# A change to a kernel

A Trainium2 kernel in raw Bass. Each change is traced through the code before it is run; then its result is given, and at the end why.

## The inputs

The reference program's inputs, by name, type and shape:

~~~text
L0_attn_x: float32 [4, 1024, 256]
L0_attn_conv_w: float32 [256, 1, 4]
L0_attn_conv_b: float32 [256]
L0_attn_Win: float32 [256, 80]
L0_attn_b_in: float32 [80]
L0_attn_Wout: float32 [16, 256]
L0_attn_b_out: float32 [256]
L0_attn_A_log: float32 [16]
L0_ffn_gate_w: float32 [8, 256]
L0_ffn_gate_b: float32 [8]
L0_ffn_w1: float32 [8, 256, 1024]
L0_ffn_b1: float32 [8, 1024]
L0_ffn_w2: float32 [8, 1024, 256]
L0_ffn_b2: float32 [8, 256]
L1_attn_a: float32 [64, 64]
L1_attn_b: float32 [64, 64]
L1_attn_c: float32 [64, 64]
L1_ffn_w_gate: float32 [704, 256]
L1_ffn_w_up: float32 [704, 256]
L1_ffn_w_down: float32 [256, 704]
~~~

## The kernel

This version passes the check below. Parts that the changes do not touch are left out, as marked.

~~~python
from contextlib import ExitStack
import concourse.bass as bass
from concourse import mybir
F32 = mybir.dt.float32
I32 = mybir.dt.int32
U32 = mybir.dt.uint32
ALU = mybir.AluOpType
ACT = mybir.ActivationFunctionType
AX_X = mybir.AxisListType.X
P = 128
B, L, D = 4, 1024, 256
TB = L // P
NT = B * TB
KT = D // P
LN_EPS = 1e-5
# ... lines 16 to 22 stand in the diff
SLOT_TILES = 2 * NT + E - 1
TAB = SLOT_TILES + 2
DUMMY = NT * P
XRING = 6
ROUNDS = SLOT_TILES // XRING
NK, KD = 64, 64
# ... lines 29 to 31 left out
LO_GROUPS = 8
LO_ACT = 4
PAIRS = NK // 2
# ... lines 35 to 53 left out
def build(nc, x, conv_w, conv_b, Win, b_in, Wout, b_out, A_log, gate_w, gate_b, w1, b1, w2, b2,
          ka, kb, kc, w_gate, w_up, w_down, out):
    ctx = ExitStack()
    with ctx:
        def sb(name, shape, dt=F32):
            return ctx.enter_context(nc.sbuf_tensor(name, shape, dt))
        def sem(name):
            return ctx.enter_context(nc.semaphore(name))
# ... lines 62 to 68 left out
        x_tiles = x.rearrange("b (j p) d -> p (b j) d", p=P)
# ... lines 70 to 74 left out
        W1_CUR = 2 * KT * H
        RAW = 2 * FT * D + KT * FI
        O_AT = W1_CUR + RAW + 2 * PAIRS * KD
        assert VROWS * (KD + 1) <= RAW + 2 * PAIRS * KD
        W1 = sb("W1", [P, O_AT + PAIRS * P])
        W2 = sb("W2", [P, E * HT * D])
        R = sb("R", [P, R_SIZE])
        X = sb("X", [P, NT, D])
        ident = sb("ident", [P, P])
        iota = sb("iota", [P, P])
# ... lines 85 to 93 left out
        b1T = sb("b1T", [P, E * HT])
# ... lines 95 to 98 left out
        def carve(region, at, *shape):
            n = 1
            for s in shape:
                n *= s
            v = region[:, at[0]:at[0] + n]
            at[0] += n
            if len(shape) > 1:
                names = "abcdef"[:len(shape)]
                v = v.rearrange("p (" + " ".join(names) + ") -> p " + " ".join(names),
                                **dict(zip(names, shape)))
            return v
        at = [0]
        Xf = X[:, :, :].rearrange("p i d -> p (i d)")
        xg = [carve(Xf, at, D + E) for _ in range(XRING)]
        xgT = [carve(Xf, at, KT, P) for _ in range(2)]
        hT = [carve(Xf, at, HT, P) for _ in range(2)]
        y_out = [carve(Xf, at, D) for _ in range(2)]
# ... lines 116 to 119 left out
        wq_scale, wq_inv = [kk[:, k * (FI // FB):(k + 1) * (FI // FB)] for k in range(2)]
# ... lines 121 to 130 stand in the diff
        scanC = carve(R, at, L)
        winr = carve(R, at, KT, 5 * NS)
        w96 = carve(R, at, KT, WIDE)
        cw = carve(R, at, KT, TAPS)
        cb = carve(R, at, KT)
        b_cols = carve(R, at, 5)
        b_rows = carve(R, at, 3)
        at_bias = carve(R, at, 1)
        alog = carve(R, at, 1)
        a_exp = carve(R, at, 1)
        a_neg = carve(R, at, 1)
# ... lines 142 to 144 left out
        h_half = carve(R, at, 1)
        a_mask = carve(R, at, 1).bitcast(I32)
        woG = carve(R, at, P)
        woT = carve(R, at, KT, 2 * NS)
        gwr = carve(R, at, D)
        gwT = carve(R, at, KT, 2 * NS)
# ... lines 151 to 153 left out
        lg = x1T.rearrange("p i k n -> p (i k n)")
# ... lines 155 to 159 left out
        zero_rows = carve(R, at, D)
# ... lines 161 to 166 stand in the diff
        r_oh12 = R[:, at[0] - 6 * NT * E:at[0] - 4 * NT * E]
# ... lines 168 to 173 left out
        r_first = carve(R, at, E)
        r_tok = carve(R, at, NT)
        r_reset = carve(R, at, E, NT)
        r_ones = carve(R, at, P)
        r_e = carve(R, at, 4, E)
        r_dummy = carve(R, at, 1)
        r_tf = carve(R, at, 2, TAB)
        r_nlo = carve(R, at, 2, NT)
        r_ntok = carve(R, at, NT)
# ... lines 183 to 192 left out
        woB = V_first[:, :, :].rearrange("p h n -> p (h n)")[:, 0:B * D]
        X4 = X[:, :, :].rearrange("p (b j) d -> p b j d", j=TB)
        T0 = R[:, 0:NK * P].rearrange("p (h n) -> p h n", h=NK)
        at = [0]
        G = carve(W1, at, NK, KD)
        assert at[0] <= W1_CUR
        at = [W1_CUR]
        vw = carve(W1, at, VROWS, KD + 1)
        at = [W1_CUR]
# ... lines 202 to 205 left out
        at = [W1_CUR]
# ... lines 207 to 222 left out
        at = [0]
# ... lines 224 to 227 left out
        psum = [ctx.enter_context(nc.psum_tensor(f"bank{k}", [P, 2, 512], F32)) for k in range(4)]
        w1_cur = [W1[:, k * KT * H:(k + 1) * KT * H].rearrange("p (k n) -> p k n", k=KT) for k in range(2)]
        def bank(k):
            return psum[k // 2][:, k % 2, :]
        def step_rows(v, j):
            return v.rearrange("p (b j) -> p j b", j=TB)[:, j, :]
        S = {}
        def s(name):
            if name not in S:
                S[name] = sem(name)
            return S[name]
        block = ctx.enter_context(nc.Block())
        ACT_CREDITS = ("hT_ready", "hT_ready")
        PE_CREDITS = ("y_done", "y_done", "down_done")
# ... lines 242 to 250 stand in the diff
                sp.dma_start(b_cols[own, 0:1], b_in[0:NS].rearrange("(n a) -> n a", a=1), allow_slow_non_contiguous=True
                             ).then_inc(s("cols_in"), 16)
                for k in range(2):
# ... lines 254 to 264 stand in the diff
            sp.dma_start(gbr, gate_b.rearrange("(a n) -> a n", a=1).broadcast_to([P, E])).then_inc(s("late_in"), 16)
            sp.dma_start(b1r[0:E * HT, :], b1.rearrange("e (q p) -> (e q) p", p=P)).then_inc(s("late_in"), 16)
            sp.wait_ge(s("rows_zero"), 1)
            sp.dma_start(x1_rows[DUMMY:DUMMY + P, 0:D], zero_rows).then_inc(s("x1_stored"), 16)
# ... lines 269 to 278 stand in the diff
            for j in range(TB):
                sp.wait_ge(s("x1_ready"), j + 1)
# ... lines 281 to 283 left out
            sp.dma_start(B2, b2.rearrange("(a e) n -> a (e n)", a=1).broadcast_to([P, E * D])).then_inc(s("b2_in"), 16)
            sp.wait_ge(s("probs_ready"), 1)
            sp.dma_start(p1_tiles, r_p.rearrange("p (t e) -> p t e", e=E), allow_slow_non_contiguous=True).then_inc(s("p1_stored"), 16)
# ... lines 287 to 374 left out
            with sp.Fori(0, NT) as i:
                sp.wait_ge(s("rows_done"), i + 1)
                sp.dma_start(out_tiles[:, bass.ds(i, 1), :], X[:, bass.ds(i, 1), :]).then_inc(s("stored"), 16)
            sp.wait_ge(s("stored"), 16 * NT)
        @block.gpsimd
        def _(pool):
            pool.sem_inc(s("y_free"), 2)
            nc.gpsimd.memset(ident[:, :], 0.0).then_inc(s("pool_step"), 1)
            pool.wait_ge(s("pool_step"), 1)
            nc.gpsimd.affine_select(out=ident[:, :], in_=ident[:, :], compare_op=ALU.not_equal, fill=1.0, base=0,
                                    pattern=[[-1, P]], channel_multiplier=1).then_inc(s("ident_ready"), 1)
            nc.gpsimd.memset(gwT, 0.0).then_inc(s("w96_clear"), 1)
            nc.gpsimd.memset(w96, 0.0).then_inc(s("w96_clear"), 1)
            nc.gpsimd.memset(kones, 1.0).then_inc(s("w96_clear"), 1)
            nc.gpsimd.memset(b_cols, 0.0).then_inc(s("rows_clear"), 1)
            nc.gpsimd.memset(alog, -200.0).then_inc(s("rows_clear"), 1)
            nc.gpsimd.memset(woB, 0.0).then_inc(s("rows_clear"), 1)
# ... lines 392 to 398 stand in the diff
            nc.gpsimd.iota(iota[:, :], pattern=[[1, P]], base=0, channel_multiplier=0,
                           allow_small_or_imprecise_dtypes=True).then_inc(s("pool_consts"), 1)
            nc.gpsimd.memset(neghalf[:, :], -0.5).then_inc(s("pool_consts"), 1)
            nc.gpsimd.memset(h_half, 0.0).then_inc(s("pool_consts"), 1)
# ... lines 403 to 405 left out
            def roots(g, var, done, own):
                pool.wait_ge(s(var), g + 1)
                r, m = own(rstd), own(minus)
                nc.gpsimd.tensor_tensor(r, own(ve), neghalf[:, :], ALU.pow).then_inc(s(var + "_pow"), 1)
                pool.wait_ge(s(var + "_pow"), 2 * g + 1)
# ... lines 411 to 430 stand in the diff
                pool.wait_ge(s("gather_copied"), own)
# ... lines 432 to 471 left out
            def link(ins):
                steps["n"] += 1
                ins.then_inc(s("pool_link"), 1)
                pool.wait_ge(s("pool_link"), steps["base"] + steps["n"])
# ... lines 476 to 532 left out
        def _(act):
            for name in ACT_CREDITS:
                act.sem_inc(s(name), 1)
            act.dma_start(cw, conv_w.rearrange("(k p) o t -> p k (o t)", p=P)).then_inc(s("consts_in"), 16)
# ... lines 537 to 602 stand in the diff
            def ln_apply(g, root, done, tiles):
                act.wait_ge(s(root), g + 1)
                for j in tiles:
# ... lines 606 to 619 stand in the diff
            act.wait_ge(s("places_ready"), 1)
            def place_hots(g):
                if g >= LO_GROUPS:
                    act.wait_ge(s("hot_used"), HG * (g - LO_GROUPS + 1))
                own = lo_group[g % LO_GROUPS]
                for u in range(HG):
                    i, c = u // 2, u % 2
                    nc.scalar.activation(own[:, i, c, :], iota[:, :], ACT.Square,
                                         bias=r_nlo[:, c, 2 * g + i:2 * g + i + 1]).then_inc(s("act_square"), 1)
# ... lines 629 to 633 left out
            for g in range(UNITS // HG):
# ... lines 635 to 637 left out
                for i in range(2):
                    nc.scalar.activation(hi_group[g][:, i, :, :], hi_group[g][:, i, :, :], ACT.Copy,
                                         scale=r_tok[:, 2 * g + i:2 * g + i + 1]).then_inc(s("hot_ready"), 1)
# ... lines 641 to 658 left out
            def scale(t, q):
                e = expert(t)
                act.wait_ge(s("y_biased"), t + 2)
                nc.scalar.activation(y_out[q % 2], y_out[q % 2], ACT.Copy,
                                     scale=xg[q][:, bass.ds(D + e, 1)]).then_inc(s("y_ready"), 1)
# ... lines 664 to 761 left out
        def _(pe):
# ... lines 763 to 780 stand in the diff
                nc.tensor.matmul(bank(7)[:, P:P + 1], kones[0:NK, :], ksum[0:NK, 3:4], start=True, stop=True).then_inc(s("kmean_done"), 1)
                pe.wait_ge(s("gw_centred"), 1)
# ... lines 783 to 801 stand in the diff
                    last = nc.tensor.transpose(bank(0)[:, at_:at_ + 2 * NS], woB[0:2 * NS, k * P:(k + 1) * P], ident[0:2 * NS, 0:2 * NS])
                last.then_inc(s("gate_parts"), 1)
            def parts_product():
                pe.wait_ge(s("woT_ready"), 1)
                for b in range(B):
                    for k in range(KT):
# ... lines 808 to 844 stand in the diff
                nc.tensor.matmul(psum[j % 3][:, 0, :].rearrange("p (b d) -> p b d", d=D), ident[:, :], X4[:, 0:2, j, :],
                                 start=False, stop=True).then_inc(s("y1_done"), 1)
            def logits_scan(h):
# ... lines 848 to 872 stand in the diff
                mine = g % LO_ACT == LO_ACT - 1
# ... lines 874 to 1108 left out
        def _(dve):
            for name in DVE_CREDITS:
                dve.sem_inc(s(name), 1)
            chain, scope = [0], {"sem": "dve_step", "base": 0}
            def link(ins):
# ... lines 1114 to 1120 stand in the diff
            link(V.tensor_scalar(ksum[0:E, 4:5], ksum[0:E, 4:5], 1.0 / D, None, ALU.mult))
# ... lines 1122 to 1128 left out
            dve.wait_ge(s("kmean_done"), 1)
# ... lines 1130 to 1135 stand in the diff
            dve.wait_ge(s("w96_clear"), 3)
            dve.wait_ge(s("win_in"), 16 * KT)
            pair = winr[:, :, NS:].rearrange("p k (g n e) -> p k g n e", g=2, e=2)
            wide = w96.rearrange("p k (g n) -> p k g n", g=3)
            V.tensor_copy(wide[:, :, 0, 0:NS], winr[:, :, 0:NS])
            for k in range(KT):
# ... lines 1142 to 1164 stand in the diff
            link(V.tensor_tensor(b_rows[:, 2:3], b_cols[:, 3:4], b_cols[:, 4:5], ALU.add))
            link(V.tensor_scalar(b_rows[:, 1:3], b_rows[:, 1:3], 0.5, None, ALU.mult))
            V.tensor_tensor(b_rows[:, 2:3], b_rows[:, 2:3], at_bias, ALU.add).then_inc(s("rows_bias"), 1)
            dve.wait_ge(s("a_exp"), 1)
            V.tensor_scalar(a_neg, a_exp, -1.0, None, ALU.mult)
            V.tensor_scalar(a_small, a_exp, A_EPS, None, ALU.is_lt)
# ... lines 1171 to 1211 stand in the diff
                link(last)
                for n, i in enumerate(tiles):
                    last = V.bn_aggr(mv[:, i, :], stats[:, n, :])
                link(last)
                V.tensor_scalar(own(ve), own(mv[:, :, 1]), LN_EPS, None, ALU.add).then_inc(s(done), 1)
            def ln1_in(j):
                dve.wait_ge(s("y1_done"), j + 1)
                V.tensor_tensor(X4[:, 2:4, j, :], X4[:, 2:4, j, :], psum[j % 3][:, 1, :].rearrange("p (b d) -> p b d", d=D), ALU.add
                                ).then_inc(s("y1_read"), 1)
                summed = [psum[j % 3][:, 0, D * b:D * (b + 1)] for b in range(2)]
                for n in range(2):
                    V.bn_stats(stats[:, n, :], summed[n])
                dve.wait_ge(s("y1_read"), j + 1)
                for n in range(2, 4):
                    last = V.bn_stats(stats[:, n, :], X4[:, n, j, :])
                link(last)
                for n in range(4):
# ... lines 1229 to 1243 stand in the diff
            for b in range(B):
                last = V.tensor_tensor(bje(r_p)[:, b], raw[:, b], rstd[:, b * TB:(b + 1) * TB].unsqueeze(2).broadcast_to([P, TB, E]), ALU.mult)
# ... lines 1246 to 1250 left out
            link(V.scalar_tensor_tensor(out=te(r_exc), in0=te(r_p), scalar=0.0, in1=be(r_first), op0=ALU.is_equal, op1=ALU.mult))
# ... lines 1252 to 1263 left out
            V.tensor_tensor_scan(r_exc, r_reset.rearrange("p e t -> p (e t)"), r_p2, 0.0, ALU.mult, ALU.add).then_inc(s("picked"), 1)
# ... lines 1265 to 1269 left out
            dve.wait_ge(s("ranks_done"), 1)
            link(V.tensor_scalar(r_e[:, 0, :], bank(1)[:, 0:E], 1.0 / P, (P - 1.0) / P - (P - 1.0) / (2 * P), ALU.mult, ALU.add))
            link(V.tensor_scalar(r_e[:, 0, :], r_e[:, 0, :], RINT, RINT, ALU.add, ALU.subtract))
# ... lines 1273 to 1278 stand in the diff
            link(V.tensor_reduce(r_s.rearrange("p c t -> p (c t)"), r_prod.rearrange("p (t e) -> p t e", e=E), AX_X, ALU.add))
# ... lines 1280 to 1286 left out
            def expert_of(e):
                dve.wait_ge(s("expert_step"), e)
                if e == 0:
                    V.tensor_scalar(r_tx[:, 0, :], iota[:, 0:TAB], r_e[:, 1, 0:1], None, ALU.is_ge).then_inc(s("expert_step"), 1)
# ... lines 1291 to 1337 left out
            def quantize(dst, src, n, w):
# ... lines 1339 to 1351 left out
                link(V.tensor_tensor(ww, ww, mm, ALU.subtract))
# ... lines 1353 to 1359 stand in the diff
                    taps(t)
# ... lines 1361 to 1370 left out
            def ln2_in(g):
                dve.wait_ge(s(f"x_in{g}"), 32)
# ... lines 1373 to 1385 left out
            def add_conv(n, lo, hi, parts=((0, 0), (0, 1), (1, 0), (1, 1))):
                for a, par in parts:
                    own = xs[:, n, par, a][:, lo:hi]
# ... lines 1389 to 1449 left out
            def h_product(i, k):
# ... lines 1451 to 1454 left out
                halves = lambda v: v.rearrange("p (a n) -> p a n", a=2)
# ... lines 1456 to 1533 left out
def kernel(**inputs):
# ... lines 1535 to 1539 left out
    for name in _INS:
        a = np.ascontiguousarray(inputs[name])
        arrays[f"in_{name}"] = a
        args.append(nc.dram_tensor(f"in_{name}", a.shape, mybir.dt.from_np(a.dtype), kind="ExternalInput").ap())
    for i, (shape, dtype) in enumerate(_OUTS):
        args.append(nc.dram_tensor(f"out_{i}", shape, mybir.dt.from_np(np.dtype(dtype)), kind="ExternalOutput").ap())
# ... lines 1546 to 1548 left out
~~~

## The check

Each version is built for the chip and then run in the instruction-level simulator with its race detector on. The run must end, and the outputs must be finite and agree with the reference within bounds. A version can fail by a data race, a semaphore race, a deadlock, NaN or inf, wrong values, a read of memory that it has not written, or a refusal by the build. The simulator fills memory that was never written with NaN and refuses most reads of bytes that still belong to an earlier tile.

## Change 1, to the kernel above

~~~diff
--- before.py
+++ after.py
@@ -16,7 +16,8 @@
 NS = 16
 TAPS = 4
 WIDE = 6 * NS
-XC = 3
+HL = L // 2
+EDGE = TAPS - 2
 E = 8
 H = 1024
 HT = H // P
@@ -121,10 +122,12 @@
         assert at[0] <= NT * D
         at = [0]
         xT = carve(W2, at, B, KT, L + 4)
-        xc = carve(W2, at, XC, KT, L)
-        assert at[0] <= E * HT * D
-        at = [B * KT * (L + 4)]
-        s_u, s_v, s_q, s_y = [carve(W2, at, L) for _ in range(4)]
+        xc = [carve(W2, at, KT, L) for _ in range(B - 1)]
+        xc.append(carve(W1, [O_AT], KT, L))
+        at = [0]
+        s_u, s_v, s_q, s_y = [carve(W1, at, L) for _ in range(4)]
+        assert at[0] <= W1_CUR
+        at = [B * KT * (L + 4) + (B - 1) * KT * L]
         assert at[0] <= E * HT * D
         at = [0]
         scanA = carve(R, at, L)
@@ -161,6 +164,7 @@
         before = carve(R, at, P)
         shared = at[0]
         rowD, rowB, rowC = [carve(R, at, L) for _ in range(3)]
+        edge = rowD[0:B, 0:EDGE * D]
         assert at[0] <= R_SIZE
         at = [shared]
         r_p, r_t, r_oh1, r_oh2, r_p2, r_M, r_exc, r_slot = [carve(R, at, NT * E) for _ in range(8)]
@@ -242,9 +246,10 @@
         DVE_CREDITS = ("y_biased", "v_step")
         @block.sync
         def _(sp):
-            sp.dma_start(X[:, 0:4, :], x_tiles[:, 0:4, :]).then_inc(s("x_in0"), 16)
-            for g in range(1, NT // 4):
-                sp.dma_start(X[:, 4 * g:4 * g + 4, :], x_tiles[:, 4 * g:4 * g + 4, :]).then_inc(s(f"x_in{g}"), 16)
+            for h in range(2):
+                for b in range(B):
+                    g = 2 * b + h
+                    sp.dma_start(X[:, 4 * g:4 * g + 4, :], x_tiles[:, 4 * g:4 * g + 4, :]).then_inc(s(f"x_in{g}"), 16)
             sp.wait_ge(s("rows_clear"), 3)
             for b in range(B):
                 own = slice(32 * b, 32 * b + NS)
@@ -254,11 +259,13 @@
                     sp.dma_start(b_cols[own, 1 + 2 * k:3 + 2 * k],
                                  b_in[NS + 2 * NS * k:NS + 2 * NS * (k + 1)].rearrange("(n e) -> n e", e=2),
                                  allow_slow_non_contiguous=True).then_inc(s("cols_in"), 16)
-                sp.dma_start(alog[own, :], A_log.rearrange("(n a) -> n a", a=1), allow_slow_non_contiguous=True
+            for b in range(B):
+                sp.dma_start(alog[32 * b:32 * b + NS, :], A_log.rearrange("(n a) -> n a", a=1), allow_slow_non_contiguous=True
                              ).then_inc(s("cols_in"), 16)
-                sp.dma_start(woB[own, D * b:D * (b + 1)], Wout).then_inc(s("cols_in"), 16)
+            for b in range(B):
+                sp.dma_start(woB[32 * b:32 * b + NS, D * b:D * (b + 1)], Wout).then_inc(s("late_in"), 16)
                 sp.dma_start(woB[32 * b + NS:32 * b + NS + 1, D * b:D * (b + 1)],
-                             b_out.rearrange("(a n) -> a n", a=1)).then_inc(s("cols_in"), 16)
+                             b_out.rearrange("(a n) -> a n", a=1)).then_inc(s("late_in"), 16)
             sp.dma_start(vw[NK:P, 0, 1:], kb).then_inc(s("late_in"), 16)
             for k in range(2):
                 sp.dma_start(kac[k * NK:(k + 1) * NK, 1, :], kc).then_inc(s("late_in"), 16)
@@ -269,10 +276,10 @@
             sp.dma_start(x1_rows[DUMMY:DUMMY + P, D:D + E], zero_rows[:, 0:E]).then_inc(s("x1_stored"), 16)
             sp.dma_start(x2_rows[DUMMY:DUMMY + P, :], zero_rows).then_inc(s("x1_stored"), 16)
             sp.dma_start(k_rows[:, 0:P], zero_rows[0:NK, 0:P]).then_inc(s("k_stored"), 16)
-            sp.wait_ge(s("late_in"), 16 * 5)
+            sp.wait_ge(s("late_in"), 16 * (5 + 2 * B))
             sp.dma_start(o_rows[:, 0:KD], kac[0:NK, 1, :]).then_inc(s("k_stored"), 16)
             sp.wait_ge(s("scanC_ready"), 2)
-            sp.wait_ge(s("logits_x"), B)
+            sp.wait_ge(s("logits_x"), 2 * B)
             for e in range(E):
                 sp.dma_start(W2[:, e * HT * D:(e + 1) * HT * D].rearrange("p (k n) -> p k n", k=HT),
                              w2[e].rearrange("(k p) n -> p k n", p=P)).then_inc(s("w2_in"), 16)
@@ -392,7 +399,8 @@
             nc.gpsimd.memset(before, 0.0).then_inc(s("pool_step"), 1)
             nc.gpsimd.memset(xT[:, :, :, 0:1], 0.0).then_inc(s("padded"), 1)
             nc.gpsimd.memset(xT[:, :, :, L + 1:L + 4], 0.0).then_inc(s("padded"), 1)
-            nc.gpsimd.memset(xc[:, :, :, L - 1:L], 0.0).then_inc(s("padded"), 1)
+            for b in range(B):
+                nc.gpsimd.memset(xc[b][:, :, L - 1:L], 0.0).then_inc(s("padded"), 1)
             pool.wait_ge(s("pool_step"), 2)
             nc.gpsimd.affine_select(out=before, in_=before, compare_op=ALU.is_gt, fill=-1.0, base=0,
                                     pattern=[[1, P]], channel_multiplier=-1).then_inc(s("pool_consts"), 1)
@@ -411,20 +419,21 @@
                 nc.gpsimd.tensor_tensor(m, r, own(mv[:, :, 0]), ALU.mult).then_inc(s(var + "_pow"), 1)
                 pool.wait_ge(s(var + "_pow"), 2 * g + 2)
                 nc.gpsimd.tensor_scalar(m, m, -1.0, None, ALU.mult).then_inc(s(done), 1)
-            pool.wait_ge(s("scanC_ready"), 2)
-            nc.gpsimd.iota(r_first, pattern=[[-1, E]], base=E, channel_multiplier=0,
-                           allow_small_or_imprecise_dtypes=True).then_inc(s("route_consts"), 1)
-            nc.gpsimd.iota(r_tok, pattern=[[P, NT]], base=1, channel_multiplier=1,
-                           allow_small_or_imprecise_dtypes=True).then_inc(s("route_consts"), 1)
-            nc.gpsimd.iota(r_ntok, pattern=[[-P, NT]], base=-1, channel_multiplier=-1,
-                           allow_small_or_imprecise_dtypes=True).then_inc(s("route_consts"), 1)
-            nc.gpsimd.iota(r_dummy, pattern=[[0, 1]], base=DUMMY + 1, channel_multiplier=1,
-                           allow_small_or_imprecise_dtypes=True).then_inc(s("route_consts"), 1)
-            nc.gpsimd.memset(r_ones, 1.0).then_inc(s("route_consts"), 1)
-            nc.gpsimd.memset(r_reset, 1.0).then_inc(s("pool_step"), 1)
-            pool.wait_ge(s("pool_step"), 3)
-            nc.gpsimd.memset(r_reset[:, :, 0:1], 0.0).then_inc(s("route_consts"), 1)
             for g in range(NT // 4):
+                if g == 3:
+                    pool.wait_ge(s("scanC_ready"), 2)
+                    nc.gpsimd.iota(r_first, pattern=[[-1, E]], base=E, channel_multiplier=0,
+                                   allow_small_or_imprecise_dtypes=True).then_inc(s("route_consts"), 1)
+                    nc.gpsimd.iota(r_tok, pattern=[[P, NT]], base=1, channel_multiplier=1,
+                                   allow_small_or_imprecise_dtypes=True).then_inc(s("route_consts"), 1)
+                    nc.gpsimd.iota(r_ntok, pattern=[[-P, NT]], base=-1, channel_multiplier=-1,
+                                   allow_small_or_imprecise_dtypes=True).then_inc(s("route_consts"), 1)
+                    nc.gpsimd.iota(r_dummy, pattern=[[0, 1]], base=DUMMY + 1, channel_multiplier=1,
+                                   allow_small_or_imprecise_dtypes=True).then_inc(s("route_consts"), 1)
+                    nc.gpsimd.memset(r_ones, 1.0).then_inc(s("route_consts"), 1)
+                    nc.gpsimd.memset(r_reset, 1.0).then_inc(s("pool_step"), 1)
+                    pool.wait_ge(s("pool_step"), 3)
+                    nc.gpsimd.memset(r_reset[:, :, 0:1], 0.0).then_inc(s("route_consts"), 1)
                 roots(g, "ln1_var", "ln1_root", lambda v: step_rows(v, g))
             def gather(t, k, own):
                 nc.gpsimd.tensor_copy(gather_ids[k][:, :], table_id[:, bass.ds(t, 1)]).then_inc(s("gather_copied"), 1)
@@ -537,66 +546,76 @@
             act.dma_start(cb, conv_b.rearrange("(k p) -> p k", p=P), allow_slow_non_contiguous=True).then_inc(s("consts_in"), 16)
             for k in range(2):
                 act.dma_start(kar[k * NK:(k + 1) * NK, :], ka).then_inc(s("consts_in"), 16)
+            act.dma_start(edge, x[:, HL:HL + EDGE, :].rearrange("b r d -> b (r d)")).then_inc(s("consts_in"), 16)
             act.dma_start(gwr[0:E, :], gate_w).then_inc(s("gw_in"), 16)
             for k in range(KT):
                 act.dma_start(winr[:, k, :], Win[k * P:(k + 1) * P, :]).then_inc(s("win_in"), 16)
-            def x_cols_in(b):
-                for jj in range(TB // 2):
-                    act.wait_ge(s("x_transposed"), b * (TB // 2) + jj + 1)
-                    nc.scalar.copy(xT[:, b, :, 1 + 256 * jj:257 + 256 * jj],
-                                   bank(jj % 2).rearrange("p (k n) -> p k n", k=KT)).then_inc(s("xT_ready"), 1)
-            def first_taps(b):
-                if b == 0:
-                    act.wait_ge(s("consts_in"), 16 * 4)
-                    act.wait_ge(s("padded"), 3)
-                act.wait_ge(s("xT_ready"), (b + 1) * (TB // 2))
-                if b >= XC:
-                    act.wait_ge(s("proj_done"), b - XC + 1)
+            def x_cols_in(u):
+                h, b = u // B, u % B
+                for p in range(2):
+                    act.wait_ge(s("x_transposed"), 2 * u + p + 1)
+                    skip = EDGE if h and p == 0 else 0
+                    lo = 1 + HL * h + 2 * P * p
+                    nc.scalar.copy(xT[:, b, :, lo + skip:lo + 2 * P],
+                                   bank(p).rearrange("p (k n) -> p k n", k=KT)[:, :, skip:]).then_inc(s("xT_ready"), 1)
+            def first_taps(u):
+                h, b = u // B, u % B
+                if u == 0:
+                    act.wait_ge(s("consts_in"), 16 * 5)
+                    act.wait_ge(s("padded"), 2 + B)
+                act.wait_ge(s("xT_ready"), 2 * u + 2)
                 for k in range(KT):
-                    nc.scalar.activation(xc[:, b % XC, k, 0:L - 1], xT[:, b, k, 0:L - 1], ACT.Identity, bias=cb[:, k:k + 1],
-                                         scale=cw[:, k, 0:1]).then_inc(s("first_tap"), 1)
-            def rows_in(b, kind, row):
-                nc.scalar.activation(row[32 * b:32 * b + 2 * NS, :],
-                                     psum[1 + b % 2].rearrange("p a n -> p (a n)")[2 * NS * kind:2 * NS * (kind + 1), :],
-                                     ACT.Identity, bias=b_rows[2 * NS * kind:2 * NS * (kind + 1), kind:kind + 1]
-                                     ).then_inc(s("rows_in"), 1)
-            x_cols_in(0)
-            first_taps(0)
-            x_cols_in(1)
-            first_taps(1)
-            x_cols_in(2)
-            first_taps(2)
-            act.wait_ge(s("cols_in"), 16 * 6 * B)
-            nc.scalar.activation(a_exp, alog, ACT.Exp).then_inc(s("a_exp"), 1)
-            act.wait_ge(s("rows_bias"), 1)
-            x_cols_in(3)
-            first_taps(3)
-            for b in range(B):
-                act.wait_ge(s("proj_done"), b + 1)
-                rows_in(b, 0, rowD)
-                if b < B - 1:
-                    rows_in(b, 1, rowB)
-                if b < XC - 1:
-                    rows_in(b, 2, rowC)
-                if b == XC - 1:
-                    act.wait_ge(s("gate_parts"), 1)
-                    nc.scalar.copy(b1T[:, :], bank(0)[:, 0:E * HT])
-                    nc.scalar.copy(woT.rearrange("p k n -> p (k n)"), bank(0)[:, E * HT:E * HT + 4 * NS]).then_inc(s("woT_ready"), 1)
-            halves = [slice(h * (L // 2), (h + 1) * (L // 2)) for h in range(2)]
-            for h, own in enumerate(halves):
+                    nc.scalar.activation(xc[b][:, k, HL * h:HL * h + HL - h], xT[:, b, k, HL * h:HL * h + HL - h], ACT.Identity,
+                                         bias=cb[:, k:k + 1], scale=cw[:, k, 0:1]).then_inc(s("first_tap"), 1)
+            def rows_in(u):
+                h, b = u // B, u % B
+                act.wait_ge(s("proj_done"), u + 1)
+                for kind, row in enumerate((rowD, rowB, rowC)):
+                    own = slice(2 * NS * kind, 2 * NS * (kind + 1))
+                    nc.scalar.activation(row[32 * b:32 * b + 2 * NS, HL * h:HL * (h + 1)], bank(2 + u % 4)[own, :],
+                                         ACT.Identity, bias=b_rows[own, kind:kind + 1]).then_inc(s("rows_in"), 1)
+            halves = [slice(HL * h, HL * (h + 1)) for h in range(2)]
+            def soft_log(h):
+                own = halves[h]
                 act.wait_ge(s("soft_arg"), h + 1)
                 nc.scalar.activation(s_v[:, own], s_u[:, own], ACT.Exp).then_inc(s("act_step"), 1)
-            for h, own in enumerate(halves):
                 act.wait_ge(s("act_step"), h + 1)
                 nc.scalar.activation(s_u[:, own], s_v[:, own], ACT.Ln, bias=1.0).then_inc(s("soft_log"), 1)
-            for h, own in enumerate(halves):
+            def a_bar(h):
                 act.wait_ge(s("soft_plus"), h + 1)
-                nc.scalar.activation(scanA[:, own], s_v[:, own], ACT.Exp, scale=a_neg).then_inc(s("Abar_ready"), 1)
+                nc.scalar.activation(scanA[:, halves[h]], s_v[:, halves[h]], ACT.Exp, scale=a_neg).then_inc(s("Abar_ready"), 1)
+            for u in range(5):
+                x_cols_in(u)
+                first_taps(u)
+            act.wait_ge(s("cols_in"), 16 * 4 * B)
+            nc.scalar.activation(a_exp, alog, ACT.Exp).then_inc(s("a_exp"), 1)
+            x_cols_in(5)
+            first_taps(5)
+            act.wait_ge(s("rows_bias"), 1)
+            rows_in(0)
+            rows_in(1)
+            x_cols_in(6)
+            first_taps(6)
+            rows_in(2)
+            x_cols_in(7)
+            first_taps(7)
+            rows_in(3)
+            soft_log(0)
+            act.wait_ge(s("gate_parts"), 1)
+            nc.scalar.copy(b1T[:, :], bank(0)[:, 0:E * HT])
+            nc.scalar.copy(woT.rearrange("p k n -> p (k n)"), bank(0)[:, E * HT:E * HT + 4 * NS]).then_inc(s("woT_ready"), 1)
+            rows_in(4)
+            a_bar(0)
             act.wait_ge(s("woG_done"), 1)
             for b in range(B):
                 own = slice(32 * b, 32 * b + 2 * NS)
                 last = nc.scalar.copy(woG[own, own], bank(0)[own, P:P + 2 * NS])
             last.then_inc(s("woG_ready"), 1)
+            rows_in(5)
+            rows_in(6)
+            rows_in(7)
+            soft_log(1)
+            a_bar(1)
             def logits_out(h):
                 act.wait_ge(s("logits_y"), h + 1)
                 nc.scalar.copy(lg[:, 512 * h:512 * h + 512], bank(6 + h)).then_inc(s("lg_ready"), 1)
@@ -606,14 +625,17 @@
                     last = nc.scalar.activation(X[:, j, :], X[:, j, :], ACT.Identity, bias=minus[:, j:j + 1],
                                                 scale=rstd[:, j:j + 1])
                 last.then_inc(s(done), 1)
-            for h in range(2):
-                logits_out(h)
+            logits_out(0)
             for j in range(TB):
+                if j == 3:
+                    logits_out(1)
                 act.wait_ge(s("ln1_root"), j + 1)
                 for b in range(B):
                     i = b * TB + j
                     last = nc.scalar.activation(X[:, i, :], psum[j % 3][:, 0, D * b:D * (b + 1)] if b < 2 else X[:, i, :], ACT.Identity,
                                                 bias=minus[:, i:i + 1], scale=rstd[:, i:i + 1])
+                    if b == 1:
+                        last.then_inc(s("x1_psum"), 1)
                 last.then_inc(s("x1_ready"), 1)
             act.wait_ge(s("centered"), 1)
             nc.scalar.activation(r_t, r_p, ACT.Exp).then_inc(s("route_exp"), 1)
@@ -763,18 +785,24 @@
             for name in PE_CREDITS:
                 pe.sem_inc(s(name), 1)
             pe.wait_ge(s("ident_ready"), 1)
-            def x_turned(b, lo=0, hi=TB // 2):
-                for jj in range(lo, hi):
-                    if jj % 2 == 0:
-                        pe.wait_ge(s(f"x_in{(b * TB + 2 * jj) // 4}"), 16)
-                    n = b * (TB // 2) + jj
-                    if n >= 2:
-                        pe.wait_ge(s("xT_ready"), n - 1)
+            def x_turned(u):
+                h, b = u // B, u % B
+                pe.wait_ge(s(f"x_in{2 * b + h}"), 16)
+                for p in range(2):
+                    if u:
+                        pe.wait_ge(s("xT_ready"), 2 * u + p - 1)
                     for k in range(KT):
                         for j in range(2):
-                            last = nc.tensor.transpose(bank(jj % 2)[:, 256 * k + P * j:256 * k + P * j + P],
-                                                       X[:, b * TB + 2 * jj + j, k * P:(k + 1) * P], ident[:, :])
+                            last = nc.tensor.transpose(bank(p)[:, 256 * k + P * j:256 * k + P * j + P],
+                                                       X[:, b * TB + 4 * h + 2 * p + j, k * P:(k + 1) * P], ident[:, :])
                     last.then_inc(s("x_transposed"), 1)
+            def edges_turned():
+                pe.wait_ge(s("consts_in"), 16 * 5)
+                for k in range(KT):
+                    for r in range(EDGE):
+                        at_ = B * (EDGE * k + r)
+                        last = nc.tensor.transpose(bank(7)[:, at_:at_ + B], edge[:, D * r + P * k:D * r + P * (k + 1)], ident[0:B, 0:B])
+                last.then_inc(s("gwT_done"), 1)
             def gate_turned():
                 pe.wait_ge(s("w96_clear"), 3)
                 pe.wait_ge(s("ksum_ready"), 1)
@@ -783,19 +811,18 @@
                 for k in range(KT):
                     last = nc.tensor.transpose(bank(6)[:, k * E:(k + 1) * E], gwr[0:E, k * P:(k + 1) * P], ident[0:E, 0:E])
                 last.then_inc(s("gwT_done"), 1)
-            def logits_in(b):
-                pe.wait_ge(s("xT_ready"), (b + 1) * (TB // 2))
-                pe.wait_ge(s("gwT_ready"), 1)
-                for h in range(2):
-                    for k in range(KT):
-                        last = nc.tensor.matmul(bank(6 + h)[32 * b:32 * b + 2 * NS, :], gwT[:, k, :],
-                                                xT[:, b, k, 1 + 512 * h:513 + 512 * h],
-                                                start=(k == 0), stop=False, skip_group_check=True)
+            def logits_in(u):
+                h, b = u // B, u % B
+                pe.wait_ge(s("xT_ready"), 2 * u + 2)
+                pe.wait_ge(s("gwT_ready"), 2)
+                for k in range(KT):
+                    last = nc.tensor.matmul(bank(6 + h)[32 * b:32 * b + 2 * NS, :], gwT[:, k, :],
+                                            xT[:, b, k, 1 + HL * h:1 + HL * (h + 1)],
+                                            start=(k == 0), stop=False, skip_group_check=True)
                 last.then_inc(s("logits_x"), 1)
             def parts_turned():
                 pe.wait_ge(s("xT_ready"), B * (TB // 2))
-                pe.wait_ge(s("late_in"), 16 * 5)
-                pe.wait_ge(s("cols_in"), 16 * 6 * B)
+                pe.wait_ge(s("late_in"), 16 * (5 + 2 * B))
                 nc.tensor.transpose(bank(0)[:, 0:E * HT], b1r[0:E * HT, :], ident[0:E * HT, 0:E * HT])
                 for k in range(KT):
                     at_ = E * HT + 2 * NS * k
@@ -808,37 +835,45 @@
                         last = nc.tensor.matmul(bank(0)[32 * b:32 * b + 2 * NS, P:P + 2 * NS], woT[:, k, :], gwT[:, k, :],
                                          start=(k == 0), stop=(k == KT - 1), skip_group_check=True)
                 last.then_inc(s("woG_done"), 1)
-            def project(b):
-                pe.wait_ge(s("convolved"), b + 1)
-                if b == 0:
+            def project(u):
+                h, b = u // B, u % B
+                pe.wait_ge(s("convolved"), u + 1)
+                if u == 0:
                     pe.wait_ge(s("w96_ready"), 1)
-                if b >= 2:
-                    pe.wait_ge(s("rows_in"), 3 * (b - 1))
-                for h in range(2):
-                    for k in range(KT):
-                        last = nc.tensor.matmul(psum[1 + b % 2][0:WIDE, h, :], w96[:, k, :], xc[:, b % XC, k, 512 * h:512 * h + 512],
-                                                start=(k == 0), stop=(k == KT - 1))
+                if u >= 4:
+                    pe.wait_ge(s("rows_in"), 3 * (u - 3))
+                for k in range(KT):
+                    last = nc.tensor.matmul(bank(2 + u % 4)[0:WIDE, :], w96[:, k, :], xc[b][:, k, HL * h:HL * (h + 1)],
+                                            start=(k == 0), stop=(k == KT - 1))
                 last.then_inc(s("proj_done"), 1)
             x_turned(0)
             gate_turned()
-            x_turned(1)
-            x_turned(2)
-            x_turned(3)
+            edges_turned()
+            for u in range(1, 5):
+                x_turned(u)
             project(0)
+            x_turned(5)
             project(1)
             logits_in(0)
+            x_turned(6)
             project(2)
-            parts_turned()
             logits_in(1)
+            x_turned(7)
             project(3)
-            parts_product()
-            pe.wait_ge(s("soft_plus"), 1)
             logits_in(2)
             logits_in(3)
+            parts_turned()
+            project(4)
+            logits_in(4)
+            logits_in(5)
+            project(5)
+            parts_product()
+            logits_in(6)
+            logits_in(7)
             def out_rows(j):
                 if j >= 3:
                     pe.wait_ge(s("y1_read"), j - 2)
-                    pe.wait_ge(s("x1_ready"), j - 2)
+                    pe.wait_ge(s("x1_psum"), j - 2)
                 for h in range(2):
                     last = nc.tensor.matmul(psum[j % 3][:, h, :], scanC[:, P * j:P * (j + 1)], woB[:, 512 * h:512 * h + 512],
                                             start=True, stop=(h == 1))
@@ -848,25 +883,30 @@
                 nc.tensor.matmul(bank(6 + h), woG, scanC[:, 512 * h:512 * h + 512], start=False, stop=True,
                                  skip_group_check=True).then_inc(s("logits_y"), 1)
             pe.wait_ge(s("woG_ready"), 1)
-            pe.wait_ge(s("rows_in"), 3 * (XC - 1) + 2 * (B - XC) + 1)
-            pe.wait_ge(s("rowC_in"), B - XC + 2)
             pe.wait_ge(s("scanC_ready"), 1)
             out_rows(0)
+            logits_scan(0)
+            project(6)
+            pe.wait_ge(s("rows_in"), 3 * 6)
+            out_rows(1)
+            project(7)
+            pe.wait_ge(s("rows_in"), 3 * 8)
+            out_rows(2)
+            out_rows(3)
             pe.wait_ge(s("scanC_ready"), 2)
-            out_rows(1)
-            for h in range(2):
-                logits_scan(h)
-            for j in range(2, TB):
+            out_rows(4)
+            logits_scan(1)
+            for j in range(5, TB):
                 out_rows(j)
-                if j == 4:
-                    pe.wait_ge(s("lg_ready"), 2)
-                    for i in range(TB):
-                        last = nc.tensor.transpose(bank(6 + i // 4)[:, P * (i % 4):P * (i % 4) + P], lg[:, P * i:P * (i + 1)], ident[:, :])
-                    last.then_inc(s("logits_done"), 1)
-            pe.wait_ge(s("x1_ready"), TB)
+            pe.wait_ge(s("lg_ready"), 2)
+            for i in range(TB):
+                last = nc.tensor.transpose(bank(6 + i // 4)[:, P * (i % 4):P * (i % 4) + P], lg[:, P * i:P * (i + 1)], ident[:, :])
+            last.then_inc(s("logits_done"), 1)
+            pe.wait_ge(s("x1_psum"), TB)
+            pe.wait_ge(s("y1_read"), TB)
             pe.wait_ge(s("picked"), 1)
             sums = r_exc.rearrange("p (e t) -> p t e", e=E)
-            nc.tensor.matmul(bank(1)[:, 0:E], r_ones, sums[:, NT - 1, :], start=True, stop=True)
+            nc.tensor.matmul(bank(1)[:, 0:E], r_ones, sums[:, NT - 1, :], start=True, stop=True).then_inc(s("ranks_done"), 1)
             nc.tensor.matmul(bank(0)[:, 0:NT * E], before, r_M, start=True, stop=False)
             nc.tensor.matmul(bank(0)[:, 0:NT * E].rearrange("p (t e) -> p t e", e=E), r_ones, sums, start=False, stop=True).then_inc(s("ranks_done"), 1)
             for g in range(UNITS // HG):
@@ -1114,7 +1154,7 @@
                 chain[0] += 1
                 ins.then_inc(s(scope["sem"]), 1)
                 dve.wait_ge(s(scope["sem"]), scope["base"] + chain[0])
-            dve.wait_ge(s("consts_in"), 16 * 4)
+            dve.wait_ge(s("consts_in"), 16 * 5)
             V = nc.vector
             dve.wait_ge(s("gw_in"), 16)
             link(V.tensor_reduce(ksum[0:E, 4:5], gwr[0:E, :], AX_X, ALU.add))
@@ -1130,6 +1170,9 @@
             link(V.tensor_scalar(kmask.bitcast(I32), bank(7)[:, P:P + 1], 1.0 / NK, 1e-4, ALU.mult, ALU.is_gt))
             link(V.copy_predicated(a_1, kmask.bitcast(I32).broadcast_to([P, KD]), kanorm))
             link(V.tensor_copy(vw[0:NK, 0, 1:], kac[0:NK, 0, :]))
+            dve.wait_ge(s("gwT_done"), 2)
+            V.tensor_copy(xT[:, :, :, 1 + HL:1 + HL + EDGE], bank(7)[:, 0:B * KT * EDGE].rearrange("p (k r b) -> p b k r", k=KT, b=B)
+                          ).then_inc(s("gwT_ready"), 1)
             dve.wait_ge(s("w96_clear"), 3)
             dve.wait_ge(s("gwT_done"), 1)
             V.tensor_copy(gwT[:, :, 0:E], bank(6)[:, 0:KT * E].rearrange("p (k n) -> p k n", k=KT)).then_inc(s("gwT_ready"), 1)
@@ -1142,23 +1185,26 @@
                 last = V.tensor_tensor(wide[:, k, 1:3, 0:NS], pair[:, k, :, :, 0], pair[:, k, :, :, 1], ALU.add)
             link(last)
             V.tensor_scalar(w96[:, :, 2 * NS:], w96[:, :, 2 * NS:], 0.5, None, ALU.mult).then_inc(s("w96_ready"), 1)
-            def convolve(b):
-                m = b % XC
-                dve.wait_ge(s("first_tap"), KT * (b + 1))
+            def convolve(u):
+                h, b = u // B, u % B
+                n = HL - h
+                own = slice(HL * h, HL * h + n)
+                dve.wait_ge(s("first_tap"), KT * (u + 1))
+                dve.wait_ge(s("gwT_ready"), 1)
                 for tap in range(1, TAPS):
                     for k in range(KT):
-                        last = V.scalar_tensor_tensor(out=xc[:, m, k, 0:L - 1], in0=xT[:, b, k, tap:tap + L - 1],
-                                                      scalar=cw[:, k, tap:tap + 1], in1=xc[:, m, k, 0:L - 1],
+                        last = V.scalar_tensor_tensor(out=xc[b][:, k, own], in0=xT[:, b, k, HL * h + tap:HL * h + tap + n],
+                                                      scalar=cw[:, k, tap:tap + 1], in1=xc[b][:, k, own],
                                                       op0=ALU.mult, op1=ALU.add)
                         if tap < TAPS - 1:
                             last.then_inc(s("tap_added"), 1)
                             if k == KT - 1:
-                                dve.wait_ge(s("tap_added"), KT * ((TAPS - 2) * b + tap))
+                                dve.wait_ge(s("tap_added"), KT * ((TAPS - 2) * u + tap))
                 last.then_inc(s("convolved"), 1)
             convolve(0)
             convolve(1)
             dve.wait_ge(s("pool_consts"), 6)
-            dve.wait_ge(s("cols_in"), 16 * 6 * B)
+            dve.wait_ge(s("cols_in"), 16 * 4 * B)
             link(V.tensor_reduce(at_bias, ident[:, :].rearrange("p (b n) -> p n b", n=2 * NS)[:, NS, :], AX_X, ALU.add))
             V.tensor_copy(b_rows[:, 0:1], b_cols[:, 0:1])
             V.tensor_tensor(b_rows[:, 1:2], b_cols[:, 1:2], b_cols[:, 2:3], ALU.add)
@@ -1171,41 +1217,41 @@
             link(V.tensor_scalar(a_mask, a_exp, A_EPS, None, ALU.is_lt))
             link(V.tensor_tensor(a_safe, a_neg, a_small, ALU.subtract))
             link(V.reciprocal(a_inv, a_safe))
-            convolve(2)
-            convolve(3)
-            def rows_late(b, kind, row):
-                V.tensor_scalar(row[32 * b:32 * b + 2 * NS, :],
-                                psum[1 + b % 2].rearrange("p a n -> p (a n)")[2 * NS * kind:2 * NS * (kind + 1), :],
-                                b_rows[2 * NS * kind:2 * NS * (kind + 1), kind:kind + 1], None, ALU.add).then_inc(s("rowC_in"), 1)
-            dve.wait_ge(s("proj_done"), XC)
-            rows_late(XC - 1, 2, rowC)
-            halves = [slice(h * (L // 2), (h + 1) * (L // 2)) for h in range(2)]
-            dve.wait_ge(s("rows_in"), 3 * (XC - 1) + 2 * (B - XC) + 1)
-            for h, own in enumerate(halves):
+            halves = [slice(HL * h, HL * (h + 1)) for h in range(2)]
+            def soft_arg(h):
+                dve.wait_ge(s("rows_in"), 3 * (B * h + B - 1) + 1)
+                own = halves[h]
                 V.scalar_tensor_tensor(out=s_u[:, own], in0=rowD[:, own], scalar=-1.0, in1=rowD[:, own], op0=ALU.mult, op1=ALU.min
                                        ).then_inc(s("soft_arg"), 1)
-            dve.wait_ge(s("proj_done"), B)
-            rows_late(B - 1, 1, rowB)
-            rows_late(B - 1, 2, rowC)
-            for h, own in enumerate(halves):
+            def soft_plus(h):
+                own = halves[h]
                 dve.wait_ge(s("soft_log"), h + 1)
                 V.scalar_tensor_tensor(out=s_v[:, own], in0=rowD[:, own], scalar=0.0, in1=s_u[:, own], op0=ALU.max, op1=ALU.add
                                        ).then_inc(s("soft_plus"), 1)
-            dve.wait_ge(s("soft_plus"), 2)
-            for h, own in enumerate(halves):
+                dve.wait_ge(s("soft_plus"), h + 1)
                 link(V.tensor_scalar(s_y[:, own], s_v[:, own], a_neg, 1.5, ALU.mult, ALU.add))
                 link(V.tensor_tensor(s_y[:, own], s_y[:, own], s_y[:, own], ALU.mult))
-                V.tensor_scalar(s_y[:, own], s_y[:, own], 1.0 / 6.0, 0.625, ALU.mult, ALU.add)
+                link(V.tensor_scalar(s_y[:, own], s_y[:, own], 1.0 / 6.0, 0.625, ALU.mult, ALU.add))
+            def scan(h):
+                own = halves[h]
                 dve.wait_ge(s("Abar_ready"), h + 1)
                 link(V.tensor_scalar(s_q[:, own], scanA[:, own], -1.0, a_inv, ALU.add, ALU.mult))
-                link(V.copy_predicated(s_q[:, own], a_mask.broadcast_to([P, L // 2]), s_y[:, own]))
-                if h == 0:
-                    dve.wait_ge(s("rowC_in"), B - XC + 2)
+                link(V.copy_predicated(s_q[:, own], a_mask.broadcast_to([P, HL]), s_y[:, own]))
+                dve.wait_ge(s("rows_in"), 3 * B * (h + 1))
                 link(V.tensor_tensor(rowB[:, own], s_q[:, own], rowB[:, own], ALU.mult))
                 link(V.tensor_tensor_scan(scanC[:, own], scanA[:, own], rowB[:, own], at_bias if h == 0 else h_half, ALU.mult, ALU.add))
                 if h == 0:
-                    link(V.tensor_copy(h_half, scanC[:, L // 2 - 1:L // 2]))
+                    link(V.tensor_copy(h_half, scanC[:, HL - 1:HL]))
                 V.tensor_tensor(scanC[:, own], scanC[:, own], rowC[:, own], ALU.mult).then_inc(s("scanC_ready"), 1)
+            convolve(2)
+            convolve(3)
+            convolve(4)
+            soft_arg(0)
+            convolve(5)
+            soft_plus(0)
+            scan(0)
+            convolve(6)
+            convolve(7)
             def ln_var(tiles, own, done):
                 for n, i in enumerate(tiles):
                     last = V.bn_stats(stats[:, n, :], X[:, i, :])
@@ -1229,15 +1275,21 @@
                     last = V.bn_aggr(mv[:, n * TB + j, :], stats[:, n, :])
                 link(last)
                 V.tensor_scalar(step_rows(ve, j), step_rows(mv[:, :, 1], j), LN_EPS, None, ALU.add).then_inc(s("ln1_var"), 1)
-            for j in range(TB):
+            ln1_in(0)
+            soft_arg(1)
+            ln1_in(1)
+            soft_plus(1)
+            ln1_in(2)
+            scan(1)
+            for j in range(3, TB):
                 ln1_in(j)
             te = lambda v: v.rearrange("p (t e) -> p t e", e=E)
             bt = lambda v: v.unsqueeze(2).broadcast_to([P, NT, E])
             be = lambda v: v.unsqueeze(1).broadcast_to([P, NT, E])
             bje = lambda v: v.rearrange("p (b j e) -> p b j e", b=B, j=TB)
             raw = psum[3][:, :, :].rearrange("p a n -> p (a n)").rearrange("p (j b n) -> p b j n", j=TB, b=B)[:, :, :, 0:E]
-            dve.wait_ge(s("ln1_root"), TB)
-            dve.wait_ge(s("late_in"), 16 * 5)
+            dve.wait_ge(s("ln1_var_pow"), 2 * (TB - 1) + 1)
+            dve.wait_ge(s("late_in"), 16 * (5 + 2 * B))
             dve.wait_ge(s("route_consts"), 6)
             dve.wait_ge(s("woG_ready"), 1)
             dve.wait_ge(s("logits_done"), 1)
@@ -1273,6 +1325,7 @@
             link(V.tensor_tensor_scan(r_e[:, 1, :], r_ones[:, 0:E], r_e[:, 0, :], 0.0, ALU.mult, ALU.add))
             link(V.tensor_tensor(r_e[:, 2, :], r_e[:, 1, :], r_e[:, 0, :], ALU.subtract))
             link(V.tensor_scalar(r_e[:, 2, :], r_e[:, 2, :], float(P), None, ALU.mult))
+            dve.wait_ge(s("ranks_done"), 2)
             link(V.tensor_tensor(te(r_slot), te(bank(0)[:, 0:NT * E]), be(r_e[:, 2, :]), ALU.add))
             both = lambda v: v.rearrange("p (c n) -> p c n", c=2)
             link(V.tensor_tensor(both(r_prod), both(r_oh12), r_slot.unsqueeze(1).broadcast_to([P, 2, NT * E]), ALU.mult))
@@ -1353,7 +1406,7 @@
                 return V.tensor_tensor(blocks(dst), blocks(ww), each(q_scale), ALU.mult)
             prep = [(wgu[m][0:(P if r < FT - 1 else FLAST), r, :], P if r < FT - 1 else FLAST, D)
                     for m in range(2) for r in range(FT)] + [(wdn[:, k, FHALF * a:FHALF * (a + 1)], P, FHALF) for k in range(KT) for a in range(2)]
-            dve.wait_ge(s("late_in"), 16 * 5)
+            dve.wait_ge(s("late_in"), 16 * (5 + 2 * B))
             for t in range(SLOT_TILES):
                 if t < 16:
                     v_steps(8 * t, 8 * t + 8)
~~~

### Trace

1. The hunks, in order.
 - Constants: `XC` goes; `HL = 512`, `EDGE = 2`.
 - Carving: three `xc` tiles in W2 and the fourth in W1 at `O_AT`; `s_u..s_y` move to W1 at 0.
 - `edge` is a view of `rowD[0:4, 0:512]`.
 - SP: x loads are ordered by half; `cols_in` falls to 4 per batch; the `woB` loads move to `late_in`.
 - SP: `logits_x` wait becomes `2 * B`.
 - Pool: the `xc` pads become four memsets; route constants move to g == 3.
 - ACT: edge DMA on `consts_in`; half-sized `x_cols_in`, `first_taps`, `rows_in` (units u = 0..7, h = u // 4, b = u % 4); new order; `x1_psum`.
 - PE: half-sized `x_turned`, `logits_in`, `project`; new `edges_turned` into bank 7; `ranks_done` gets two increments.
 - DVE: edge copy into xT, half `convolve`, `soft_arg`, `soft_plus` and `scan` interleaved with `ln1_in`; `ln1_var_pow` replaces a wait.

2. Space and counts. xT takes 4·2·1028 = 8224 floats of W2 and three `xc` take 6144, 14368 in all against E·HT·D = 16384. The fourth `xc` needs 2048 from O_AT, where PAIRS·P = 4096 stand. The scratch takes 4·1024 = 4096 = W1_CUR. Other users of those W1 parts are partly in left-out lines. `cols_in`: three loads plus `alog`, times 4, is 16, as the new waits `16 * 4 * B` say. `late_in`: gbr, b1r, vw and two kac make 5, plus 8 woB, matching `16 * (5 + 2 * B)`. `padded`: 2 + 4, matching `2 + B`. `consts_in`: cw, cb, two kar and edge make 5. All agree.

3. Does half 0 of the convolution see the right columns? For u = 0, tap 3 reads xT columns 3 to 514. Token columns 1 to 512 come from `x_cols_in(0)`; 513 and 514 must come from the edge. The copy writes `xT[:, :, :, 1 + HL:1 + HL + EDGE]`, that is 513 and 514, holding x rows 512 and 513, the rows of `x[:, HL:HL + EDGE, :]`. The index is right. `x_cols_in(4)` with p = 0 starts at 515 and skips two, so nothing writes 513 and 514 twice.

4. Who waits for the edge copy? Its increment is the first `gwT_ready`. The readers:
 - DVE `convolve(u)`: `dve.wait_ge(s("gwT_ready"), 1)` precedes the taps. The first increment on the DVE is the edge copy, and the gwT copy follows it there. Ordered.
 - PE `logits_in(u)`: `pe.wait_ge(s("gwT_ready"), 2)`. Ordered.
 - ACT `first_taps(u)`: for h = 0 it reads columns 0 to 511, no edge column. For u = 4 it reads `xT[:, 0, k, 512:1023]`, since HL·h = 512 and the length is 511. That span holds 513 and 514. Its waits are `act.wait_ge(s("xT_ready"), 2 * u + 2)`, here 10, and at u = 0 `consts_in` and `padded`. None names `gwT_ready`.

5. Is there a transitive order that covers step 4? ACT runs `for u in range(5): x_cols_in(u); first_taps(u)` before its `cols_in` and `rows_bias` waits, so every wait before `first_taps(4)` counts.
 - `xT_ready` is incremented by ACT's own copies.
 - `x_transposed` comes from the PE. Before `x_turned(4)` the PE runs `x_turned(0)`, `gate_turned()`, `edges_turned()` and `x_turned(1..3)`. Its waits are `ident_ready`, `x_in`, `xT_ready`, `w96_clear`, `ksum_ready`, `gw_centred` and `consts_in`.
 - The DVE-side ones, `ksum_ready` and `gw_centred`, feed `gate_turned`. The edge copy instead waits `gwT_done` 2, which the PE raises at the end of `edges_turned`, after both. So neither can stand behind the edge copy.
 - `consts_in` and `padded` are a DMA queue and Pool.
 The PE's `x_turned(1..4)` does not wait for the edge copy either. Only `project(0)`, through `convolved`, follows it, and it comes after `x_turned(4)`.
 So the DVE write of xT columns 513 and 514 for batch 0 and the ACT read of them in `first_taps(4)` have no chain between them. The same holds for `first_taps(5)` until `rows_bias`: ACT's waits before it are `cols_in` (DMA), and `x_transposed` 12, which is raised by `x_turned(5)` after `project(0)`; that one waits `convolved` 1, which follows the edge copy. So u = 5 is ordered and only u = 4 is exposed. The Trainium skill's architecture overview says engines run in parallel and synchronise only through semaphores, and that unsynchronised access to the same memory is a hazard. This is a race.

6. Bank 7 in `edges_turned`. `gate_turned` writes `bank(7)[:, P:P + 1]` with `kmean_done`, and the DVE reads it in the `kmask` line after `dve.wait_ge(s("kmean_done"), 1)`. The PE goes on: `gw_centred`, bank 6, then transposes to `bank(7)` columns 0 to 15 over all partitions. Does anything hold these until the `kmask` read ends? The wait is `consts_in` 80, which the DVE already passed at its head. `gw_centred` is raised in left-out lines, but the DVE must wait `gwT_done` soon after, and none of the printed lines between the `kmask` read and that wait raises it; it lies earlier or on another engine. So a PE write and a DVE read share bank 7 unordered. The PSUM page of the Trainium skill says a TensorE write against a VectorE read of one bank and quadrant collides even on disjoint columns. A second unordered pair.

7. PSUM elsewhere. `project(u)` uses banks 2 to 5 and, for u = 4, waits `rows_in` 3. `project(7)` (bank 5) waits 12, after `rows_in(3)`. `out_rows(1)` on banks 2 and 3 waits 18, covering u = 0, 1, 4, 5. `out_rows(2)` on banks 4 and 5 waits 24. `out_rows(3)` waits `y1_read` 1 and `x1_psum` 1. These close.

8. Deadlock. `soft_arg(0)` wants `rows_in` 10, raised in `rows_in(3)`, which needs `project(3)` and `convolve(3)`, before it on the DVE. `soft_arg(1)` wants 22, in `rows_in(7)`; that needs `project(7)`, which follows `out_rows(1)`, whose `rows_in` 18 is met by `rows_in(5)`, after `woG_done`. `parts_product` precedes that on the PE and its `woT_ready` comes before `rows_in(4)` on ACT; `project(5)` needs `convolve(5)`, before `soft_plus(0)`. `scan(0)` wants 12. `scan(1)` after `ln1_in(2)` needs `y1_done` 3 from `out_rows(2)`, which needs only half 0 of scanC. Pool's g == 3 wait for `scanC_ready` 2 stands after the roots for j = 0 to 2, enough for `out_rows(4)` and `(5)`. `logits_out(1)` at j == 3 follows `logits_scan(1)`, which needs `x1_psum` 2. No cycle.

9. Weighing. The count and space checks close and no cycle appears. Two accesses lack an order: the ACT read of xT columns 513 and 514 in `first_taps(4)` against the DVE edge copy, and the PE edge transposes against the DVE `kmask` read in bank 7. Either should be named by a race detector before any values are compared. The forecast is a data race.

Verdict before the run: it fails with a data race (chance of passing: 6 in 100).

### Result

The version failed with a data race.

~~~text
PsumBankConflict: PSUM bank conflict (core 0): DVE READ(bank3) and the earlier PE WRITE(bank3) both use PSUM bank 7, partitions 0-31, and nothing orders them: the earlier instruction is PE instruction #15 and engine DVE is only synchronized with PE instructions through #9.
Prior Instruction I-3562 :  PE Matmult out=[dt.float32@bank3_set+524:[[1024, 128], [1, 4]]] in=[dt.float32@ident_set:[[128, 4], [1, 4]], dt.float32@R_set+5132:[[8320, 4], [1, 128]]] start_tensor_calc=True stop_tensor_calc=True is_transpose=True tile_size=(32, 128) tile_position=(0, 0)  update:S[gwT_done]++1
Current Instruction I-5782 : DVE TensorScalarPtr wait:S[kmean_done]>=1 out=[dt.int32@R_set+4363:[[8320, 128], [1, 1]]] in=[dt.float32@bank3_set+640:[[1024, 128], [1, 1]], 0.015625, 0.0001] op0=AluOpType.mult reverse0=False op1=AluOpType.is_gt reverse1=False apply_transpose=False is_tensor_scalar_addr=False is_scalar_tensor_tensor=False is_tensor_tensor_scan=False negate_second_output=False  update:S[dve_step]++1
  Fil
~~~

## Trying a fix

Step 6 found it: `bank3` of the message is `bank(7)`; the PE transpose raising `gwT_done` is from `edges_turned`, the DVE read waiting `kmean_done` is `kmask`. `bank(2)` is idle until `project(0)`, which `convolved` orders. Step 5's race in `first_taps(4)` needs `gwT_ready` 1 too.

~~~diff
--- before.py
+++ after.py
@@ -565,4 +565,6 @@
                     act.wait_ge(s("padded"), 2 + B)
                 act.wait_ge(s("xT_ready"), 2 * u + 2)
+                if u == B:
+                    act.wait_ge(s("gwT_ready"), 1)
                 for k in range(KT):
                     nc.scalar.activation(xc[b][:, k, HL * h:HL * h + HL - h], xT[:, b, k, HL * h:HL * h + HL - h], ACT.Identity,
@@ -802,5 +804,5 @@
                     for r in range(EDGE):
                         at_ = B * (EDGE * k + r)
-                        last = nc.tensor.transpose(bank(7)[:, at_:at_ + B], edge[:, D * r + P * k:D * r + P * (k + 1)], ident[0:B, 0:B])
+                        last = nc.tensor.transpose(bank(2)[:, at_:at_ + B], edge[:, D * r + P * k:D * r + P * (k + 1)], ident[0:B, 0:B])
                 last.then_inc(s("gwT_done"), 1)
             def gate_turned():
@@ -1172,5 +1174,5 @@
             link(V.tensor_copy(vw[0:NK, 0, 1:], kac[0:NK, 0, :]))
             dve.wait_ge(s("gwT_done"), 2)
-            V.tensor_copy(xT[:, :, :, 1 + HL:1 + HL + EDGE], bank(7)[:, 0:B * KT * EDGE].rearrange("p (k r b) -> p b k r", k=KT, b=B)
+            V.tensor_copy(xT[:, :, :, 1 + HL:1 + HL + EDGE], bank(2)[:, 0:B * KT * EDGE].rearrange("p (k r b) -> p b k r", k=KT, b=B)
                           ).then_inc(s("gwT_ready"), 1)
             dve.wait_ge(s("w96_clear"), 3)
~~~

The transposes no longer share a bank with the `kmask` read, and `project(0)` reaches `bank(2)` only after `convolved` 1, hence after the edge copy. The new ACT wait closes no cycle: the edge copy needs only `gate_turned` and `edges_turned`, ahead of `x_turned(1)`. No count or space total changes. The remaining risk is a hidden second fault, likely over the W1 parts that left-out lines also use. Chance of passing: 72 in 100.

The patched version passed the check.

The run confirms that the patched version passes, not either hunk alone; it was not run on a chip. The patch cures both pairs; it gives up the overlap of ACT's `first_taps(4)` with the edge copy. `bank3` is `psum[3]`, which holds banks 6 and 7; offset 524 selects bank 7. "Needs only" is false: the edge copy also stands behind `dve.wait_ge(s("gw_in"), 16)` and behind left-out DVE lines; that the new wait closes no cycle is shown by the run, which ended. The W1 risk was a guess at left-out lines.

## Why change 1 failed

The checker goes by bank and partitions, so columns 0 to 15 against column 128 do not separate the two accesses. Before the change, the next printed PE write to bank 7 after `kmean_done` was in `logits_in(0)`. It waited `gwT_ready` 1, which the DVE raised after its `kmask` read.

The second pair, not reported by the message, falls under the overview page's rule that engines are ordered only through semaphores.

On a chip, not run, harm is possible: the PSUM page says a TensorE write against a VectorE read in one bank and quadrant collides even at disjoint columns, raising an error and giving mostly wrong reads, if the two overlap in time.

The trace in hindsight. The forecast of a data race was right, and step 6 decided it. Its remark on `gw_centred` rested on left-out lines; the message supports it, as it says that nothing orders the two accesses. Steps 4 and 5 found a second fault that the message does not report. In step 5 the clause "The same holds for `first_taps(5)` until `rows_bias`" is false, and the step then contradicts it: ACT waits for `rows_bias` only after `first_taps(5)`, which is already ordered through `x_transposed` 12 and `convolved` 1. The patched version adds a wait for it, but no run tested the code without that wait and with the bank pair cured, so that fault rests on the code. The pass supports the counts and the absence of a deadlock. Step 2's unseen W1 users remain unprinted.

To carry over. When a change adds an access to a PSUM bank already used, list the other engines' reads and writes in the same bank and quadrant, and for each find the wait, or chain of waits, that orders the two; disjoint columns do not help. When a value gains a new producer, check every engine that reads it, not only the nearest.
